# Output store path and cross-batch waits of the FFN half reworked: completion wait moved to the sync engine, waits trimmed on the vector and tensor engines

A Trainium2 kernel in raw Bass, reviewed for correctness before it was run.

## The reference

~~~python
import numpy as np
import jax
import jax.numpy as jnp
def _softmax(x, axis=-1):
    return jax.nn.softmax(x, axis=axis)
def _gelu(x):
    return jax.nn.gelu(x, approximate=True)
def _silu(x):
    return jax.nn.silu(x)
def _sigmoid(x):
    return jax.nn.sigmoid(x)
def _layernorm(x, axis=-1, eps=1e-05):
    m = jnp.mean(x, axis=axis, keepdims=True)
    v = jnp.var(x, axis=axis, keepdims=True)
    return (x - m) / jnp.sqrt(v + eps)
def _scatter_add(tgt, idx, src, axis=0):
    return tgt.at[idx].add(src)
def _segment_sum(src, seg, n):
    return jax.ops.segment_sum(src, seg, n)
kernel_name = 'mk_flamingo_gated_d1_seqx_r8_118798'
def setup_inputs(seed: int=0):
    np.random.seed(seed)
    _w = jnp.asarray
    def _rec_inputs():
        import jax
        import jax.numpy as jnp
        _rk = jax.random.key(seed)
        x = -0.0002928 + 1 * jax.random.normal(jax.random.fold_in(_rk, 1), (16, 128, 256), jnp.float32)
        _lenS = 128 - jax.random.randint(jax.random.fold_in(_rk, 7), (16,), 0, max(1, 128 // 4) + 1, jnp.int32)
        _lenS2 = 128 - jax.random.randint(jax.random.fold_in(_rk, 8), (16,), 0, max(1, 128 // 4) + 1, jnp.int32)
        _ctx_2048P = jax.random.normal(jax.random.fold_in(_rk, 11), (16, 16, 256), jnp.float32)
        _ctx_2048c = jax.random.dirichlet(jax.random.fold_in(_rk, 511), 0.3 * jnp.ones((16,), jnp.float32), (16, 128))
        _ctx_2048t = jnp.einsum('bsk,bkd->bsd', _ctx_2048c, _ctx_2048P)
        _ctx_2048t = _ctx_2048t * jax.lax.rsqrt(jnp.mean(jnp.square(_ctx_2048t)) + 1e-12) * 0.953939
        ctx_2048 = -1.39393e-06 + 0.999914 * (_ctx_2048t + 0.3 * jax.random.normal(jax.random.fold_in(_rk, 611), (16, 128, 256), jnp.float32))
        _g = jax.random.normal(jax.random.fold_in(_rk, 9001), (2, 1), jnp.float32)
        _g = jnp.sign(_g) * jnp.maximum(jnp.abs(_g), 1.0) + (_g == 0) * 1.0
        g_xattn = _g[0]
        g_ffn = _g[1]
        return (x, ctx_2048, g_xattn, g_ffn)
    x, ctx_2048, g_xattn, g_ffn = _rec_inputs()
    def _L0_xattn_setup():
        import jax, jax.numpy as jnp
        import numpy as np
        HID = 256
        H = 32
        HK = 8
        G = H // HK
        D = HID // H
        T = 128
        W_ATT = 32
        W_SSM = 64
        def _heads(x, n):
            B, Tt, _ = x.shape
            return x.reshape(B, Tt, n, D).transpose(0, 2, 1, 3)
        def _attend(q, k, v):
            pos = jnp.arange(T)
            rel = pos[None, :] - pos[:, None]
            slopes = jnp.power(2.0, -8.0 * jnp.arange(H, dtype=jnp.float32) / H)
            alibi = slopes[:, None, None] * rel.astype(jnp.float32)
            bias = jnp.concatenate([alibi, alibi], axis=-1)
            delta = -rel
            ssm_mask = (delta >= 0) & (delta < W_SSM)
            att_mask = (delta >= 0) & (delta < W_ATT)
            mask = jnp.concatenate([ssm_mask, att_mask], axis=-1)
            scores = jnp.einsum('bhqd,bhkd->bhqk', q, k) / np.sqrt(D).astype(np.float32)
            scores = scores + bias[None]
            scores = jnp.where(mask[None, None], scores, -jnp.inf)
            wei = jax.nn.softmax(scores, axis=-1)
            return jnp.einsum('bhqk,bhkd->bhqd', wei, v)
        key = jax.random.key(seed)
        ks = jax.random.split(key, 8)
        s = lambda fan_in: 1.0 / np.sqrt(fan_in)
        return {'hidden_states': jax.random.normal(ks[0], (2, T, HID), jnp.float32), 'ssm_states': jax.random.normal(ks[1], (2, T, HID), jnp.float32), 'Wq': jax.random.normal(ks[2], (2 * HID, HID), jnp.float32) * s(2 * HID), 'Wk': jax.random.normal(ks[3], (HID, HK * D), jnp.float32) * s(HID), 'Wv': jax.random.normal(ks[4], (HID, HK * D), jnp.float32) * s(HID), 'Wsk': jax.random.normal(ks[5], (HID, HK * D), jnp.float32) * s(HID), 'Wsv': jax.random.normal(ks[6], (HID, HK * D), jnp.float32) * s(HID), 'Wo': jax.random.normal(ks[7], (HID, HID), jnp.float32) * s(HID)}
    _L0_xattn_all = _L0_xattn_setup()
    _L0_xattn_in = {k: v for k, v in _L0_xattn_all.items() if k in ('Wq', 'Wk', 'Wv', 'Wsk', 'Wsv', 'Wo')}
    del _L0_xattn_all
    def _L0_ffn_setup():
        import jax, jax.numpy as jnp
        import numpy as np
        B, T, D = (2, 128, 256)
        H, K, DK = (4, 8, 64)
        E = 2048
        NK = 128
        key = jax.random.key(seed)
        k1, k2, k3, k4, k5 = jax.random.split(key, 5)
        x = jax.random.normal(k1, (B, T, D), dtype=jnp.float32)
        Wq = jax.random.normal(k2, (D, 2 * H * DK), dtype=jnp.float32) * 0.02
        keys = jax.random.normal(k3, (H, NK, 2, DK), dtype=jnp.float32) * 0.02
        e_down = jax.random.normal(k4, (E, D), dtype=jnp.float32) * 0.01
        e_up = jax.random.normal(k5, (E, D), dtype=jnp.float32) * 0.01
        return {'x': x, 'Wq': Wq, 'keys': keys, 'e_down': e_down, 'e_up': e_up}
    _L0_ffn_all = _L0_ffn_setup()
    _L0_ffn_in = {k: v for k, v in _L0_ffn_all.items() if k in ('Wq', 'keys', 'e_down', 'e_up')}
    del _L0_ffn_all
    return {'x': x, 'ctx_2048': ctx_2048, 'g_xattn': g_xattn, 'g_ffn': g_ffn, 'L0_xattn_Wq': _L0_xattn_in['Wq'], 'L0_xattn_Wk': _L0_xattn_in['Wk'], 'L0_xattn_Wv': _L0_xattn_in['Wv'], 'L0_xattn_Wsk': _L0_xattn_in['Wsk'], 'L0_xattn_Wsv': _L0_xattn_in['Wsv'], 'L0_xattn_Wo': _L0_xattn_in['Wo'], 'L0_ffn_Wq': _L0_ffn_in['Wq'], 'L0_ffn_keys': _L0_ffn_in['keys'], 'L0_ffn_e_down': _L0_ffn_in['e_down'], 'L0_ffn_e_up': _L0_ffn_in['e_up']}
def reference(x, ctx_2048, g_xattn, g_ffn, L0_xattn_Wq, L0_xattn_Wk, L0_xattn_Wv, L0_xattn_Wsk, L0_xattn_Wsv, L0_xattn_Wo, L0_ffn_Wq, L0_ffn_keys, L0_ffn_e_down, L0_ffn_e_up):
    import jax
    import jax.numpy as jnp
    def _L0_xattn_ref(hidden_states, ssm_states, Wq, Wk, Wv, Wsk, Wsv, Wo):
        import jax, jax.numpy as jnp
        import numpy as np
        HID = 256
        H = 32
        HK = 8
        G = H // HK
        D = HID // H
        T = 128
        W_ATT = 32
        W_SSM = 64
        def _heads(x, n):
            B, Tt, _ = x.shape
            return x.reshape(B, Tt, n, D).transpose(0, 2, 1, 3)
        def _attend(q, k, v):
            pos = jnp.arange(T)
            rel = pos[None, :] - pos[:, None]
            slopes = jnp.power(2.0, -8.0 * jnp.arange(H, dtype=jnp.float32) / H)
            alibi = slopes[:, None, None] * rel.astype(jnp.float32)
            bias = jnp.concatenate([alibi, alibi], axis=-1)
            delta = -rel
            ssm_mask = (delta >= 0) & (delta < W_SSM)
            att_mask = (delta >= 0) & (delta < W_ATT)
            mask = jnp.concatenate([ssm_mask, att_mask], axis=-1)
            scores = jnp.einsum('bhqd,bhkd->bhqk', q, k) / np.sqrt(D).astype(np.float32)
            scores = scores + bias[None]
            scores = jnp.where(mask[None, None], scores, -jnp.inf)
            wei = jax.nn.softmax(scores, axis=-1)
            return jnp.einsum('bhqk,bhkd->bhqd', wei, v)
        B = hidden_states.shape[0]
        q = _heads(jnp.concatenate([ssm_states, hidden_states], axis=-1) @ Wq, H)
        k = _heads(hidden_states @ Wk, HK)
        v = _heads(hidden_states @ Wv, HK)
        ssm_k = _heads(ssm_states @ Wsk, HK)
        ssm_v = _heads(ssm_states @ Wsv, HK)
        rep = lambda x: jnp.repeat(x, G, axis=1)
        kcat = jnp.concatenate([rep(ssm_k), rep(k)], axis=2)
        vcat = jnp.concatenate([rep(ssm_v), rep(v)], axis=2)
        o = _attend(q, kcat, vcat)
        o = o.transpose(0, 2, 1, 3).reshape(B, T, HID)
        return o @ Wo
    def _L0_ffn_ref(x, Wq, keys, e_down, e_up):
        import jax, jax.numpy as jnp
        import numpy as np
        B, T, D = (2, 128, 256)
        H, K, DK = (4, 8, 64)
        E = 2048
        NK = 128
        b, t, d = x.shape
        q = (x @ Wq).reshape(b, t, H, 2, DK)
        q1, q2 = (q[..., 0, :], q[..., 1, :])
        sim1 = jnp.einsum('bthd,hkd->bthk', q1, keys[:, :, 0, :])
        sim2 = jnp.einsum('bthd,hkd->bthk', q2, keys[:, :, 1, :])
        s1, i1 = jax.lax.top_k(sim1, K)
        s2, i2 = jax.lax.top_k(sim2, K)
        all_scores = (s1[..., :, None] + s2[..., None, :]).reshape(b, t, H, K * K)
        all_indices = (i1[..., :, None] * NK + i2[..., None, :]).reshape(b, t, H, K * K)
        final_scores, pk_idx = jax.lax.top_k(all_scores, K)
        final_indices = jnp.take_along_axis(all_indices, pk_idx, axis=-1)
        w_down = e_down[final_indices]
        w_up = e_up[final_indices]
        hidden = jnp.einsum('btd,bthkd->bthk', x, w_down)
        hidden = jax.nn.silu(hidden)
        hidden = hidden * jax.nn.relu(final_scores)
        out = jnp.einsum('bthk,bthkd->btd', hidden, w_up)
        return out
    x = x + jnp.tanh(g_xattn[0]) * _L0_xattn_ref(_layernorm(x, axis=-1), ctx_2048, L0_xattn_Wq, L0_xattn_Wk, L0_xattn_Wv, L0_xattn_Wsk, L0_xattn_Wsv, L0_xattn_Wo)
    x = x + jnp.tanh(g_ffn[0]) * _L0_ffn_ref(_layernorm(x, axis=-1), L0_ffn_Wq, L0_ffn_keys, L0_ffn_e_down, L0_ffn_e_up)
    return x
_drawn_inputs = setup_inputs
def setup_inputs(seed=0):
    import zlib
    import numpy as np
    out = dict(_drawn_inputs(seed))
    spreads = {}
    factors = {'L0_ffn_Wq': 8.0, 'L0_ffn_keys': 8.0, 'L0_ffn_e_down': 8.0, 'L0_ffn_e_up': 8.0}
    for name, (base, spread) in spreads.items():
        noise = np.random.default_rng([zlib.crc32(name.encode()), seed]).standard_normal(out[name].shape)
        drawn = base * np.exp(spread * noise) if base else spread * noise
        out[name] = jnp.asarray(drawn.astype(out[name].dtype))
    for name, factor in factors.items():
        out[name] = (out[name] * factor).astype(out[name].dtype)
    return out
~~~

## The kernel before

This version passed the check below.

~~~python
from contextlib import ExitStack
import numpy as np
import concourse.bass as bass
from concourse import mybir
F32 = mybir.dt.float32
BF16 = mybir.dt.bfloat16
U32 = mybir.dt.uint32
ALU = mybir.AluOpType
ACT = mybir.ActivationFunctionType
AX_X = mybir.AxisListType.X
B, T, HID = 16, 128, 256
KC = HID // 128
NH, NKV, D = 32, 8, 8
NP = NH // 2
W_SSM, W_ATT = 64, 32
QB = 64
K1, K2, K3 = 128, 128, 96
KALL = K1 + K2 + K3
A3_LO = T - K3
Q_PART = [0, 0, 0, 1, 1, 2]
K_PART = [0, 1, 2, 0, 1, 0]
R_QK = len(Q_PART) * D
R_ALIBI, N_ALIBI = R_QK, 3
R_MASK = R_ALIBI + N_ALIBI
R_MAX, N_MAX = R_MASK + QB, 2
ROWS = R_MAX + N_MAX
MASKED = -1e30
FH, FK, DK, NK, E = 4, 8, 64, 128, 2048
NI1 = E // NK
NPICK = FH * FK
NG = T // 4
EPS = 1e-5
STORES = 5 * 16
QK_DMAS = len(Q_PART) * 2 * 16
M_DMAS = N_MAX * 16
NFILL = 12
def program(nc, x, ctx_t, g, wq, wk, wv, wsk, wsv, wo, fwq, keys_t, down_t, up,
            c_ident, c_krows, c_qrows, c_iota2, c_iota1, c_ranks, out):
    st = ExitStack()
    with st:
        def sb(name, shape, dt=F32):
            return st.enter_context(nc.sbuf_tensor(name, shape, dt))
        def ps(name):
            return st.enter_context(nc.psum_tensor(name, [128, 512], F32))
        def sem(name):
            return st.enter_context(nc.semaphore(name))
        wq_sb = sb("wq_sb", [128, 2 * KC, HID])
        wk_sb = sb("wk_sb", [128, 2, KC, NKV * D])
        wv_sb = sb("wv_sb", [128, 2, KC, NKV * D])
        wo_sb = sb("wo_sb", [128, 2, HID])
        fwq_sb = sb("fwq_sb", [128, KC, 2 * FH * DK])
        keys_sb = sb("keys_sb", [128, FH, NK])
        down_sb = sb("down_sb", [128, KC, E])
        up_sb = sb("up_sb", [128, NI1, HID])
        ident = sb("ident", [128, 128])
        iota2 = sb("iota2", [128, NK, NG], BF16)
        iota1 = sb("iota1", [128, 4, NI1, NG], BF16)
        ranks = sb("ranks", [128, FK])
        gates = sb("gates", [128, 2])
        half_neg = sb("half_neg", [128, 1])
        x_in = sb("x_in", [128, HID])
        x_res = sb("x_res", [128, HID])
        ctx_sb = sb("ctx_sb", [128, KC, T])
        stats = sb("stats", [128, 6])
        mv = sb("mv", [128, 2])
        var_eps = sb("var_eps", [128, 1])
        rstd = sb("rstd", [128, 1])
        xn = sb("xn", [128, HID])
        xn_t = sb("xn_t", [128, KC, T])
        qk_parts = sb("qk_parts", [128, 3, 3 * T], BF16)
        qk_rest = sb("qk_rest", [128, 3 * T])
        q_op = sb("q_op", [ROWS, NP, 2, 2 * QB], BF16)
        k_op = sb("k_op", [ROWS, NKV, KALL], BF16)
        v_sb = sb("v_sb", [128, 3, NKV, D + 1])
        m_neg = sb("m_neg", [128, NP, 2])
        mt_parts = sb("mt_parts", [2 * NP, N_MAX, 128], BF16)
        probs = sb("probs", [128, 2, 3, 512])
        rden = sb("rden", [128, 2 * NP])
        o_norm = sb("o_norm", [128, 2 * NP, D])
        o_t = sb("o_t", [128, 2, T])
        x2 = sb("x2", [128, HID])
        stats2 = sb("stats2", [128, 6])
        mv2 = sb("mv2", [128, 2])
        var_eps2 = sb("var_eps2", [128, 1])
        rstd2 = sb("rstd2", [128, 1])
        xn2 = sb("xn2", [128, HID])
        xn2_t = sb("xn2_t", [128, KC, T])
        fq_t = sb("fq_t", [128, FH, T])
        sims = sb("sims", [128, 2, FH, NK])
        top_s = sb("top_s", [128, 2, FH, FK])
        top_i = sb("top_i", [128, 2, FH, FK], U32)
        top_if = sb("top_if", [128, 2 * FH, FK])
        pair_s = sb("pair_s", [128, FH, FK, FK])
        fin_s = sb("fin_s", [128, FH, FK])
        fin_i = sb("fin_i", [128, NPICK], U32)
        rank12 = sb("rank12", [128, 2, NPICK], U32)
        hot_r = sb("hot_r", [128, 2 * NPICK, FK])
        val_r = sb("val_r", [128, 2 * NPICK, FK])
        pick_i = sb("pick_i", [128, 2, NPICK])
        beyond = sb("beyond", [128, NPICK])
        picks = sb("picks", [128, 3, NPICK])
        picks_t = sb("picks_t", [128, 3, NG])
        ib = sb("ib", [128, 2, NG], BF16)
        w_parts = sb("w_parts", [128, 3, NG], BF16)
        w_rest = sb("w_rest", [128, NG])
        hot2 = sb("hot2", [128, NK, NG], BF16)
        hot1 = sb("hot1", [128, 4 * NI1, NG], BF16)
        w_hot1 = sb("w_hot1", [128, 3, 4 * NI1, NG], BF16)
        th = sb("th", [128, 2, 512])
        hs = sb("hs", [128, NI1, T])
        act_t = sb("act_t", [128, NI1, T])
        y = sb("y", [128, HID])
        q_scratch = nc.dram_tensor("q_scratch", (3, D, NP, 2 * T), BF16, kind="Internal").ap()
        k_scratch = nc.dram_tensor("k_scratch", (3, D, NKV, KALL), BF16, kind="Internal").ap()
        score_ps = [ps("score_ps0"), ps("score_ps1")]
        o_ps = ps("o_ps")
        att_ps = ps("att_ps")
        h_ps = [ps("h_ps0"), ps("h_ps1")]
        c_ps = ps("c_ps")
        ffn_ps = ps("ffn_ps")
        coef_ps = [c_ps, h_ps[0], h_ps[1], c_ps]
        att_w_loaded = sem("att_w_loaded")
        ffn_w_loaded = sem("ffn_w_loaded")
        up_loaded = sem("up_loaded")
        x_loaded = sem("x_loaded")
        ctx_loaded = sem("ctx_loaded")
        res_loaded = sem("res_loaded")
        parts_stored = sem("parts_stored")
        operands_loaded = sem("operands_loaded")
        max_loaded = sem("max_loaded")
        out_stored = sem("out_stored")
        setup_done = sem("setup_done")
        wq_scaled = sem("wq_scaled")
        gates_ready = sem("gates_ready")
        var_ready = sem("var_ready")
        rstd_ready = sem("rstd_ready")
        xn_ready = sem("xn_ready")
        xn_transposed = sem("xn_transposed")
        xn_t_ready = sem("xn_t_ready")
        qk_projected = sem("qk_projected")
        v_projected = sem("v_projected")
        v_ready = sem("v_ready")
        first_v_ready = sem("first_v_ready")
        hi_ready = sem("hi_ready")
        rest_ready = sem("rest_ready")
        mid_ready = sem("mid_ready")
        parts_ready = sem("parts_ready")
        max_filled = sem("max_filled")
        max_taken = sem("max_taken")
        max_transposed = sem("max_transposed")
        max_split = sem("max_split")
        scores_filled = sem("scores_filled")
        exp_done = sem("exp_done")
        pv_done = sem("pv_done")
        o_normed = sem("o_normed")
        o_transposed = sem("o_transposed")
        o_t_ready = sem("o_t_ready")
        wo_done = sem("wo_done")
        x2_ready = sem("x2_ready")
        var2_ready = sem("var2_ready")
        rstd2_ready = sem("rstd2_ready")
        xn2_ready = sem("xn2_ready")
        xn2_transposed = sem("xn2_transposed")
        xn2_t_ready = sem("xn2_t_ready")
        fq_projected = sem("fq_projected")
        fq_t_ready = sem("fq_t_ready")
        sims_filled = sem("sims_filled")
        sims_ready = sem("sims_ready")
        hot2_ready = sem("hot2_ready")
        hot1_ready = sem("hot1_ready")
        h_filled = sem("h_filled")
        tanh_done = sem("tanh_done")
        hs_ready = sem("hs_ready")
        coef_filled = sem("coef_filled")
        act_ready = sem("act_ready")
        up_done = sem("up_done")
        y_ready = sem("y_ready")
        dve_step = sem("dve_step")
        block = st.enter_context(nc.Block())
        @block.sync
        def _(sp):
            def load(dst, src, s):
                sp.dma_start(dst, src).then_inc(s, 16)
            load(x_in[:, :], x[0, :, :], x_loaded)
            load(ctx_sb[:, :, :], ctx_t[0, :, :, :], ctx_loaded)
            load(ident[:, :], c_ident[:, :], att_w_loaded)
            load(wq_sb[:, :, :], wq.rearrange("(k p) n -> p k n", p=128), att_w_loaded)
            for a, (kk, vv) in enumerate(((wsk, wsv), (wk, wv))):
                load(wk_sb[:, a], kk.rearrange("(k p) n -> p k n", p=128), att_w_loaded)
                load(wv_sb[:, a], vv.rearrange("(k p) n -> p k n", p=128), att_w_loaded)
            load(k_op[R_ALIBI:ROWS, :, :], c_krows[:, :, :], att_w_loaded)
            load(q_op[R_ALIBI:R_MAX, :, :, :], c_qrows[:, :, :, :], att_w_loaded)
            load(wo_sb[:, :, :], wo[:, :, :], att_w_loaded)
            load(gates[:, :], g[:, :], att_w_loaded)
            def operands(i):
                sp.wait_ge(parts_ready, i + 1)
                load(q_scratch.rearrange("a d n t -> (d n) a t"), qk_parts[:, :, 0:2 * T], parts_stored)
                for a, lo, n, at in ((0, 0, QB, 0), (1, 0, QB, QB), (0, 0, T, K1), (1, A3_LO, K3, K1 + K2)):
                    load(k_scratch[:, :, :, at:at + n].rearrange("a d n t -> (d n) a t"),
                         qk_parts[64 * a:64 * a + 64, :, 2 * T + lo:2 * T + lo + n], parts_stored)
                sp.wait_ge(parts_stored, STORES * (i + 1))
                for r, (pq, pk) in enumerate(zip(Q_PART, K_PART)):
                    rows = slice(D * r, D * r + D)
                    load(q_op[rows, :, :, :].rearrange("r p b t -> r (p b t)"), q_scratch[pq].rearrange("d n t -> d (n t)"), operands_loaded)
                    load(k_op[rows, :, :].rearrange("r n t -> r (n t)"), k_scratch[pk].rearrange("d n t -> d (n t)"), operands_loaded)
            def prefetch(i):
                sp.wait_ge(xn_ready, i)
                load(x_in[:, :], x[i, :, :], x_loaded)
                sp.wait_ge(v_projected, i)
                load(ctx_sb[:, :, :], ctx_t[i, :, :, :], ctx_loaded)
            def residual(i):
                sp.wait_ge(x2_ready, i)
                load(x_res[:, :], x[i, :, :], res_loaded)
            def maxima(i):
                sp.wait_ge(max_split, i + 1)
                for part in range(N_MAX):
                    row = R_MAX + part
                    load(q_op[row:row + 1, :, :, :].rearrange("r p b t -> r (p b) t"), mt_parts[:, part, :], max_loaded)
            def store(j):
                sp.wait_ge(y_ready, j + 1)
                sp.dma_start(out[j, :, :], y[:, :]).then_inc(out_stored, 16)
            operands(0)
            load(fwq_sb[:, :, :], fwq.rearrange("(k p) n -> p k n", p=128), ffn_w_loaded)
            load(keys_sb[:, :, :], keys_t[:, :, :], ffn_w_loaded)
            load(ranks[:, :], c_ranks[:, :], ffn_w_loaded)
            prefetch(1)
            load(x_res[:, :], x[0, :, :], res_loaded)
            load(down_sb[:, :, :], down_t.rearrange("(k p) n -> p k n", p=128), ffn_w_loaded)
            load(iota2[:, :, :], c_iota2[:, :, :], ffn_w_loaded)
            load(iota1[:, :, :, :], c_iota1[:, :, :, :], ffn_w_loaded)
            maxima(0)
            load(up_sb[:, :, :], up.rearrange("(a p) n -> p a n", p=128), up_loaded)
            with sp.Fori(1, B - 1) as i:
                operands(i)
                prefetch(i + 1)
                residual(i)
                maxima(i)
                store(i - 1)
            operands(B - 1)
            residual(B - 1)
            maxima(B - 1)
            store(B - 2)
            store(B - 1)
            sp.wait_ge(out_stored, 16 * B)
        @block.gpsimd
        def _(pool):
            pool.memset(half_neg[:, :], -0.5).then_inc(setup_done, 1)
            pool.memset(v_sb[:, :, :, D:D + 1], 1.0).then_inc(setup_done, 1)
            pool.wait_ge(setup_done, 1)
            def norm1(i):
                pool.wait_ge(var_ready, i + 1)
                pool.tensor_tensor(rstd[:, :], var_eps[:, :], half_neg[:, :], ALU.pow).then_inc(rstd_ready, 1)
            def norm2(i):
                pool.wait_ge(var2_ready, i + 1)
                pool.tensor_tensor(rstd2[:, :], var_eps2[:, :], half_neg[:, :], ALU.pow).then_inc(rstd2_ready, 1)
            norm1(0)
            norm2(0)
            with pool.Fori(1, B) as i:
                norm1(i)
                norm2(i)
        @block.scalar
        def _(act):
            act.wait_ge(att_w_loaded, 10 * 16)
            nc.scalar.mul(wq_sb[:, :, :], wq_sb[:, :, :], float(D) ** -0.5).then_inc(wq_scaled, 1)
            nc.scalar.activation(gates[:, :], gates[:, :], ACT.Tanh).then_inc(gates_ready, 1)
            act.wait_ge(setup_done, 2)
            def att_head(i):
                act.wait_ge(xn_transposed, i + 1)
                nc.scalar.copy(xn_t[:, :, :], att_ps[:, 0:KC * T].rearrange("p (k t) -> p k t", t=T)).then_inc(xn_t_ready, 1)
            def att_parts(i):
                act.wait_ge(qk_projected, i + 1)
                act.wait_ge(parts_stored, STORES * i)
                blocks = "p (h b q) -> p b h q"
                nc.scalar.copy(qk_parts[:, 0, 0:2 * T].rearrange("p (b h q) -> p b h q", b=2, h=2),
                               score_ps[0][:, 0:2 * T].rearrange(blocks, h=2, b=2))
                nc.scalar.copy(qk_parts[:, 0, 2 * T:3 * T], score_ps[0][:, 2 * T:3 * T]).then_inc(hi_ready, 1)
                act.wait_ge(v_projected, i + 1)
                v = score_ps[1][:, 0:3 * NKV * D].rearrange("p (n h d) -> p n h d", n=3, d=D)
                nc.scalar.copy(v_sb[:, 1, :, 0:D], v[:, 1])
                nc.scalar.copy(v_sb[0:K3, 2, :, 0:D], v[0:K3, 2]).then_inc(v_ready, 1)
                act.wait_ge(rest_ready, i + 1)
                nc.scalar.copy(qk_parts[:, 1, :], qk_rest[:, :]).then_inc(mid_ready, 1)
            def ffn_head(j):
                act.wait_ge(xn2_transposed, j + 1)
                nc.scalar.copy(xn2_t[:, :, :], ffn_ps[:, 0:KC * T].rearrange("p (k t) -> p k t", t=T)).then_inc(xn2_t_ready, 1)
            def ffn_sims(j):
                act.wait_ge(fq_projected, j + 1)
                nc.scalar.copy(fq_t[:, :, :], c_ps[:, :].rearrange("p (h t) -> p h t", t=T)).then_inc(fq_t_ready, 1)
                act.wait_ge(sims_filled, j + 1)
                for half in range(2):
                    nc.scalar.copy(sims[:, half], h_ps[half][:, :].rearrange("p (h n) -> p h n", n=NK)).then_inc(sims_ready, 1)
            def tanhs(j):
                for c in range(4):
                    act.wait_ge(h_filled, 4 * j + c + 1)
                    nc.scalar.activation(th[:, c % 2, :], h_ps[c % 2][:, :], ACT.Tanh, scale=0.5).then_inc(tanh_done, 1)
            def exps(i):
                for c in range(4):
                    act.wait_ge(pv_done, 4 * i + c - 1 if c else 4 * i)
                    for s in range(3):
                        n = 3 * c + s
                        keys = K3 if s == 2 else 128
                        act.wait_ge(scores_filled, NFILL * i + n + 1)
                        nc.scalar.activation(probs[0:keys, c % 2, s, :], score_ps[n % 2][0:keys, :], ACT.Exp).then_inc(exp_done, 1)
            def att_tail(i):
                act.wait_ge(o_transposed, i + 1)
                src = att_ps[:, 0:2 * 128].rearrange("p (b h q) -> p h b q", b=2, h=2)
                nc.scalar.copy(o_t[:, :, :].rearrange("p h (b q) -> p h b q", b=2), src).then_inc(o_t_ready, 1)
            att_head(0)
            att_parts(0)
            exps(0)
            att_tail(0)
            with act.Fori(1, B) as i:
                att_head(i)
                ffn_head(i - 1)
                att_parts(i)
                ffn_sims(i - 1)
                tanhs(i - 1)
                exps(i)
                att_tail(i)
            ffn_head(B - 1)
            ffn_sims(B - 1)
            tanhs(B - 1)
        @block.vector
        def _(dve):
            v = nc.vector
            steps = {"n": 0}
            def link(ins):
                steps["n"] += 1
                ins.then_inc(dve_step, 1)
                dve.wait_ge(dve_step, steps["n"])
            def restart():
                dve.sem_clear(dve_step)
                steps["n"] = 0
            def norm(src, stats, mv, var_eps, rstd, xn, var_sem, rstd_sem, i):
                link(v.bn_stats(stats[:, :], src))
                link(v.bn_aggr(mv[:, :], stats[:, :]))
                v.tensor_scalar_add(var_eps[:, :], mv[:, 1:2], EPS).then_inc(var_sem, 1)
                dve.wait_ge(rstd_sem, i + 1)
                return v.tensor_scalar(xn[:, :], src, mv[:, 0:1], rstd[:, 0:1], ALU.subtract, ALU.mult)
            def att_head(i):
                dve.wait_ge(x_loaded, 16 * i + 16)
                dve.wait_ge(xn_transposed, i)
                norm(x_in[:, :], stats, mv, var_eps, rstd, xn, var_ready, rstd_ready, i).then_inc(xn_ready, 1)
            def att_parts(i):
                dve.wait_ge(hi_ready, i + 1)
                blocks, put = "p (h b q) -> p b h q", "p (b h q) -> p b h q"
                v.tensor_tensor(qk_rest[:, 0:2 * T].rearrange(put, b=2, h=2), score_ps[0][:, 0:2 * T].rearrange(blocks, h=2, b=2),
                                qk_parts[:, 0, 0:2 * T].rearrange(put, b=2, h=2), ALU.subtract)
                v.tensor_tensor(qk_rest[:, 2 * T:3 * T], score_ps[0][:, 2 * T:3 * T], qk_parts[:, 0, 2 * T:3 * T],
                                ALU.subtract).then_inc(rest_ready, 1)
                dve.wait_ge(mid_ready, i + 1)
                v.tensor_tensor(qk_parts[:, 2, :], qk_rest[:, :], qk_parts[:, 1, :], ALU.subtract).then_inc(parts_ready, 1)
            def first_v(upper):
                r = slice(64 * upper, 64 * upper + 64)
                src = score_ps[1][r, (1 - upper) * NKV * D:(2 - upper) * NKV * D]
                v.tensor_copy(v_sb[r, 0, :, 0:D], src.rearrange("p (h d) -> p h d", d=D)).then_inc(first_v_ready, 1)
            def top(j, att):
                for half in range(2):
                    dve.wait_ge(sims_ready, 2 * j + half + 1)
                    if att:
                        first_v(half)
                    for h in range(FH):
                        last = v.max(top_s[:, half, h], sims[:, half, h])
                link(last)
                for half in range(2):
                    for h in range(FH):
                        last = v.max_index(top_i[:, half, h], top_s[:, half, h], sims[:, half, h])
                link(v.tensor_tensor(pair_s[:, :, :, :], top_s[:, 0].unsqueeze(3).broadcast_to([128, FH, FK, FK]),
                                     top_s[:, 1].unsqueeze(2).broadcast_to([128, FH, FK, FK]), ALU.add))
                v.tensor_copy(top_if[:, :, :], top_i[:, :, :, :].rearrange("p a h k -> p (a h) k"))
                for h in range(FH):
                    last = v.max(fin_s[:, h], pair_s[:, h].rearrange("p a b -> p (a b)"))
                link(last)
                for h in range(FH):
                    last = v.max_index(fin_i[:, h * FK:(h + 1) * FK], fin_s[:, h], pair_s[:, h].rearrange("p a b -> p (a b)"))
                link(last)
                v.tensor_scalar(rank12[:, 0, :], fin_i[:, :], 3, None, ALU.logical_shift_right)
                link(v.tensor_scalar(rank12[:, 1, :], fin_i[:, :], FK - 1, None, ALU.bitwise_and))
                link(v.tensor_tensor(hot_r[:, :, :],
                                     rank12[:, :, :].rearrange("p a n -> p (a n)").unsqueeze(2).broadcast_to([128, 2 * NPICK, FK]),
                                     ranks[:, :].unsqueeze(1).broadcast_to([128, 2 * NPICK, FK]), ALU.is_equal))
                link(v.tensor_tensor(val_r[:, :, :].rearrange("p (a k) r -> p a k r", k=FK),
                                     hot_r[:, :, :].rearrange("p (a k) r -> p a k r", k=FK),
                                     top_if[:, :, :].unsqueeze(2).broadcast_to([128, 2 * FH, FK, FK]), ALU.mult))
                link(v.tensor_reduce(pick_i[:, :, :].rearrange("p a n -> p (a n)"), val_r[:, :, :], AX_X, ALU.add))
                v.tensor_scalar(beyond[:, :], pick_i[:, 0, :], float(NI1), float(NK - 1), ALU.is_ge, ALU.mult)
                v.tensor_scalar(picks[:, 0, :], pick_i[:, 0, :], float(NI1 - 1), None, ALU.min)
                link(v.tensor_scalar(picks[:, 2, :], fin_s[:, :, :].rearrange("p h k -> p (h k)"), 0.0, 0.5, ALU.max, ALU.mult))
                link(v.tensor_tensor(picks[:, 1, :], pick_i[:, 1, :], beyond[:, :], ALU.max))
                link(v.transpose(picks_t[:, :, :].rearrange("p a g -> p (a g)"), picks[:, :, :].rearrange("p a n -> p (a n)")))
                v.tensor_copy(ib[:, :, :], picks_t[:, 0:2, :])
                link(v.tensor_copy(w_parts[:, 0, :], picks_t[:, 2, :]))
                link(v.tensor_tensor(w_rest[:, :], picks_t[:, 2, :], w_parts[:, 0, :], ALU.subtract))
                v.tensor_tensor(hot2[:, :, :], iota2[:, :, :], ib[:, 1, :].unsqueeze(1).broadcast_to([128, NK, NG]),
                                ALU.is_equal).then_inc(hot2_ready, 1)
                link(v.tensor_copy(w_parts[:, 1, :], w_rest[:, :]))
                v.tensor_tensor(hot1[:, :, :], iota1[:, :, :, :].rearrange("p j a g -> p (j a) g"),
                                ib[:, 0, :].unsqueeze(1).broadcast_to([128, 4 * NI1, NG]), ALU.is_equal)
                link(v.tensor_tensor(w_parts[:, 2, :], w_rest[:, :], w_parts[:, 1, :], ALU.subtract))
                for part in range(3):
                    v.tensor_tensor(w_hot1[:, part], hot1[:, :, :],
                                    w_parts[:, part, :].unsqueeze(1).broadcast_to([128, 4 * NI1, NG]), ALU.mult).then_inc(hot1_ready, 1)
            def hidden(j, c):
                dve.wait_ge(tanh_done, 4 * j + c + 1)
                v.scalar_tensor_tensor(out=hs[:, 4 * c:4 * c + 4, :].rearrange("p a t -> p (a t)"), in0=th[:, c % 2, :],
                                       scalar=1.0, in1=h_ps[c % 2][:, :], op0=ALU.add, op1=ALU.mult).then_inc(hs_ready, 1)
            def maxima(i, n):
                dve.wait_ge(max_filled, NFILL * i + n + 1)
                bank = score_ps[n % 2]
                if n < 4:
                    dst, src = m_neg[:, 4 * n:4 * n + 4, 0], bank[:, :].rearrange("p (a k) -> p a k", k=K1)
                else:
                    m = n - 4
                    dst = m_neg[:, 2 * m:2 * m + 2, 1]
                    src = bank[:, 0:2 * (K2 + K3)].rearrange("p (a k) -> p a k", k=K2 + K3)
                v.tensor_reduce(dst, src, AX_X, ALU.max, negate=True).then_inc(max_taken, 1)
            def max_parts(i):
                dve.wait_ge(max_transposed, i + 1)
                dve.wait_ge(max_loaded, M_DMAS * i)
                mt = att_ps[0:2 * NP, 2 * T:3 * T]
                link(v.tensor_copy(mt_parts[:, 0, :], mt))
                v.tensor_tensor(mt_parts[:, 1, :], mt, mt_parts[:, 0, :], ALU.subtract).then_inc(max_split, 1)
            def activations(j):
                for c in range(4):
                    dve.wait_ge(coef_filled, 4 * j + c + 1)
                    if c == 0:
                        dve.wait_ge(hs_ready, 4 * j + 4)
                    gs = slice(c * 8, c * 8 + 8)
                    view = "p a (j g) -> p g j a"
                    v.tensor_tensor(act_t[:, :, :].rearrange(view, j=4)[:, gs],
                                    coef_ps[c][:, :].rearrange("p (g j a) -> p g j a", j=4, a=NI1),
                                    hs[:, :, :].rearrange(view, j=4)[:, gs], ALU.mult).then_inc(act_ready, 1)
            def ffn_tail(j):
                dve.wait_ge(up_done, j + 1)
                dve.wait_ge(out_stored, 16 * j)
                v.scalar_tensor_tensor(out=y[:, :], in0=ffn_ps[:, HID:2 * HID], scalar=gates[:, 1:2], in1=x2[:, :],
                                       op0=ALU.mult, op1=ALU.add).then_inc(y_ready, 1)
            def att_tail(i):
                dve.wait_ge(pv_done, 4 * i + 4)
                o = o_ps[:, 0:2 * NP * (D + 1)].rearrange("p (n d) -> p n d", d=D + 1)
                link(v.reciprocal(rden[:, :], o[:, :, D]))
                v.tensor_tensor(o_norm[:, :, :], o[:, :, 0:D], rden[:, :].unsqueeze(2).broadcast_to([128, 2 * NP, D]),
                                ALU.mult).then_inc(o_normed, 1)
                dve.wait_ge(wo_done, i + 1)
                dve.wait_ge(res_loaded, 16 * i + 16)
                v.scalar_tensor_tensor(out=x2[:, :], in0=att_ps[:, HID:2 * HID], scalar=gates[:, 0:1], in1=x_res[:, :],
                                       op0=ALU.mult, op1=ALU.add).then_inc(x2_ready, 1)
                dve.wait_ge(x2_ready, i + 1)
                dve.wait_ge(xn2_transposed, i)
                norm(x2[:, :], stats2, mv2, var_eps2, rstd2, xn2, var2_ready, rstd2_ready, i).then_inc(xn2_ready, 1)
            def batch(i, att, ffn):
                j = i - 1
                if att:
                    att_head(i)
                    att_parts(i)
                    dve.wait_ge(v_projected, i + 1)
                    if not ffn:
                        first_v(0)
                        first_v(1)
                if ffn:
                    top(j, att)
                for c in range(4):
                    if ffn:
                        hidden(j, c)
                    if att:
                        for n in range(3 * c, 3 * c + 3):
                            maxima(i, n)
                if att:
                    max_parts(i)
                if ffn:
                    activations(j)
                    ffn_tail(j)
                if att:
                    att_tail(i)
            dve.wait_ge(gates_ready, 1)
            batch(0, True, False)
            with dve.Fori(1, B) as i:
                restart()
                dve.wait_ge(ffn_w_loaded, 6 * 16)
                batch(i, True, True)
            restart()
            batch(B, False, True)
        @block.tensor
        def _(pe):
            mm = nc.tensor.matmul
            def att_head(i):
                pe.wait_ge(xn_ready, i + 1)
                pe.wait_ge(o_t_ready, i)
                for k in range(KC):
                    last = nc.tensor.transpose(att_ps[:, k * T:(k + 1) * T], xn[:, k * 128:(k + 1) * 128], ident[:, :])
                last.then_inc(xn_transposed, 1)
            def ffn_head(j):
                pe.wait_ge(xn2_ready, j + 1)
                for k in range(KC):
                    last = nc.tensor.transpose(ffn_ps[:, k * T:(k + 1) * T], xn2[:, k * 128:(k + 1) * 128], ident[:, :])
                last.then_inc(xn2_transposed, 1)
            def project(i):
                pe.wait_ge(ctx_loaded, 16 * i + 16)
                pe.wait_ge(xn_t_ready, i + 1)
                pe.wait_ge(exp_done, NFILL * i)
                src = [ctx_sb, xn_t]
                for c in range(2):
                    for k in range(2 * KC):
                        mm(score_ps[0][:, c * T:(c + 1) * T], wq_sb[:, k, c * 128:(c + 1) * 128],
                           src[k // KC][:, k % KC, :], start=(k == 0), stop=(k == 2 * KC - 1))
                for a in range(2):
                    for k in range(KC):
                        last = mm(score_ps[0][64 * a:64 * a + 64, 2 * T:3 * T], wk_sb[:, a, k, :], src[a][:, k, :],
                                  start=(k == 0), stop=(k == KC - 1))
                last.then_inc(qk_projected, 1)
                n = NKV * D
                for slot, a, rows, lo, m in ((0, 1, 64, 0, 64), (1, 0, 0, 0, T), (2, 1, 0, A3_LO, K3)):
                    for k in range(KC):
                        last = mm(score_ps[1][rows:rows + m, slot * n:(slot + 1) * n], src[a][:, k, lo:lo + m],
                                  wv_sb[:, a, k, :], start=(k == 0), stop=(k == KC - 1))
                last.then_inc(v_projected, 1)
            def sub_keys(j):
                pe.wait_ge(xn2_t_ready, j + 1)
                pe.wait_ge(act_ready, 4 * j)
                for h in range(FH):
                    for k in range(KC):
                        last = mm(c_ps[:, h * T:(h + 1) * T], fwq_sb[:, k, h * 128:(h + 1) * 128], xn2_t[:, k, :],
                                  start=(k == 0), stop=(k == KC - 1))
                last.then_inc(fq_projected, 1)
                pe.wait_ge(fq_t_ready, j + 1)
                for h in range(FH):
                    for half in range(2):
                        r = slice(64 * half, 64 * half + 64)
                        last = mm(h_ps[half][:, h * NK:(h + 1) * NK], fq_t[r, h, :], keys_sb[r, h, :], start=True, stop=True)
                last.then_inc(sims_filled, 1)
            def hidden(j, c):
                if c < 2:
                    pe.wait_ge(sims_ready, 2 * j + c + 1)
                else:
                    pe.wait_ge(hs_ready, 4 * j + c - 1)
                for a in range(4):
                    for k in range(KC):
                        at = (4 * c + a) * NK
                        last = mm(h_ps[c % 2][:, a * T:(a + 1) * T], down_sb[:, k, at:at + NK], xn2_t[:, k, :],
                                  start=(k == 0), stop=(k == KC - 1))
                last.then_inc(h_filled, 1)
            def max_scores(i, n):
                if n == 0:
                    pe.wait_ge(operands_loaded, QK_DMAS * (i + 1))
                    pe.wait_ge(rest_ready, i + 1)
                elif n == 1:
                    pe.wait_ge(v_ready, i + 1)
                    pe.wait_ge(first_v_ready, 2 * i + 2)
                else:
                    pe.wait_ge(max_taken, NFILL * i + n - 1)
                qb = 0 if n < 4 else 1
                pairs = range(4 * n, 4 * n + 4) if n < 4 else range(2 * (n - 4), 2 * (n - 4) + 2)
                lo, width = (0, K1) if qb == 0 else (K1, K2 + K3)
                for at, p in enumerate(pairs):
                    last = mm(score_ps[n % 2][:, at * width:(at + 1) * width],
                              q_op[0:R_MAX, p, qb, :],
                              k_op[0:R_MAX, p // 2, lo:lo + width], start=True, stop=True)
                last.then_inc(max_filled, 1)
            def transpose_max(i):
                pe.wait_ge(max_taken, NFILL * i + NFILL)
                pe.wait_ge(x2_ready, i)
                nc.tensor.transpose(att_ps[0:2 * NP, 2 * T:3 * T], m_neg[:, :, :].rearrange("p n b -> p (n b)"),
                                    ident[:, :]).then_inc(max_transposed, 1)
            def coefficients(j, c):
                if c == 0:
                    pe.wait_ge(hot2_ready, j + 1)
                    pe.wait_ge(hot1_ready, 3 * j + 3)
                elif c < 3:
                    pe.wait_ge(hs_ready, 4 * j + 2 + c)
                else:
                    pe.wait_ge(act_ready, 4 * j + 1)
                for gi in range(8):
                    gg = 8 * c + gi
                    for part in range(3):
                        last = mm(coef_ps[c][:, gi * 64:(gi + 1) * 64], hot2[:, :, gg], w_hot1[:, part, :, gg],
                                  start=(part == 0), stop=(part == 2))
                last.then_inc(coef_filled, 1)
            def scores(i, c, s):
                n = 3 * c + s
                if n == 0:
                    pe.wait_ge(max_loaded, M_DMAS * (i + 1))
                if n >= 2:
                    pe.wait_ge(exp_done, NFILL * i + n - 1)
                bank = score_ps[n % 2]
                for at in range(2):
                    kv = 2 * c + (at if s == 2 else s)
                    tile = 2 if s == 2 else at
                    qb = 0 if tile == 0 else 1
                    lo, keys = ((0, K1), (K1, K2), (K1 + K2, K3))[tile]
                    last = mm(bank[0:keys, at * 256:(at + 1) * 256], k_op[:, kv, lo:lo + keys],
                              q_op[:, 2 * kv:2 * kv + 2, qb, :], start=True, stop=True)
                last.then_inc(scores_filled, 1)
            def times_v(i, c):
                pe.wait_ge(exp_done, NFILL * i + 3 * c + 3)
                if c == 0:
                    pe.wait_ge(o_normed, i)
                for h in range(2):
                    kv = 2 * c + h
                    for pair in range(2):
                        p = 2 * kv + pair
                        cols = slice(pair * 128, pair * 128 + 128)
                        cols2 = slice(256 + pair * 128, 256 + pair * 128 + 128)
                        cols3 = slice(h * 256 + pair * 128, h * 256 + pair * 128 + 128)
                        w = D + 1
                        o0, o1 = o_ps[:, p * w:(p + 1) * w], o_ps[:, (NP + p) * w:(NP + p + 1) * w]
                        mm(o0, probs[:, c % 2, h, cols], v_sb[:, 0, kv, :], start=True, stop=True)
                        mm(o1, probs[:, c % 2, h, cols2], v_sb[:, 1, kv, :], start=True, stop=False)
                        last = mm(o1, probs[0:K3, c % 2, 2, cols3], v_sb[0:K3, 2, kv, :], start=False, stop=True)
                last.then_inc(pv_done, 1)
            def up_project(j, a):
                if a == 0:
                    pe.wait_ge(act_ready, 4 * j + 4)
                    pe.wait_ge(y_ready, j)
                last = mm(ffn_ps[:, HID:2 * HID], act_t[:, a, :], up_sb[:, a, :], start=(a == 0), stop=(a == NI1 - 1))
                if a == NI1 - 1:
                    last.then_inc(up_done, 1)
            def att_tail(i):
                pe.wait_ge(o_normed, i + 1)
                for qb in range(2):
                    last = nc.tensor.transpose(att_ps[:, qb * 128:(qb + 1) * 128],
                                               o_norm[:, qb * NP:(qb + 1) * NP, :].rearrange("p n d -> p (n d)"), ident[:, :])
                last.then_inc(o_transposed, 1)
                pe.wait_ge(o_t_ready, i + 1)
                for h in range(2):
                    last = mm(att_ps[:, HID:2 * HID], o_t[:, h, :], wo_sb[:, h, :], start=(h == 0), stop=(h == 1))
                last.then_inc(wo_done, 1)
            def batch(i, att, ffn):
                j = i - 1
                if att:
                    att_head(i)
                if ffn:
                    ffn_head(j)
                if att:
                    project(i)
                if ffn:
                    sub_keys(j)
                for c in range(4):
                    if ffn:
                        hidden(j, c)
                    if att:
                        for n in range(3 * c, 3 * c + 3):
                            max_scores(i, n)
                if att:
                    transpose_max(i)
                if ffn:
                    for c in range(4):
                        coefficients(j, c)
                for c in range(4):
                    if att:
                        for s in range(3):
                            scores(i, c, s)
                    if ffn:
                        for a in range(4 * c, 4 * c + 4):
                            up_project(j, a)
                    if att and c:
                        times_v(i, c - 1)
                if att:
                    times_v(i, 3)
                    att_tail(i)
            pe.wait_ge(att_w_loaded, 10 * 16)
            pe.wait_ge(wq_scaled, 1)
            pe.wait_ge(setup_done, 2)
            batch(0, True, False)
            pe.wait_ge(ffn_w_loaded, 6 * 16)
            pe.wait_ge(up_loaded, 16)
            with pe.Fori(1, B) as i:
                batch(i, True, True)
            batch(B, False, True)
def constants():
    import ml_dtypes
    bf = ml_dtypes.bfloat16
    keys = np.concatenate([np.arange(QB), np.arange(QB), np.arange(T), np.arange(A3_LO, T)])
    window = np.concatenate([np.full(QB, W_SSM), np.full(QB, W_ATT), np.full(K2, W_SSM), np.full(K3, W_ATT)])
    first = np.concatenate([np.zeros(K1), np.full(K2 + K3, QB)])
    delta = first[None, :] + np.arange(QB)[:, None] - keys[None, :]
    krows = np.concatenate([
        np.broadcast_to(keys, (N_ALIBI, KALL)),
        np.where((delta >= 0) & (delta < window[None, :]), 0.0, MASKED),
        np.ones((N_MAX, KALL)),
    ])
    krows = np.broadcast_to(krows[:, None, :], (ROWS - R_ALIBI, NKV, KALL)).astype(bf)
    slope = np.power(np.float32(2.0), (-8.0 * np.arange(NH, dtype=np.float32) / NH).astype(np.float32)).astype(np.float32)
    rest, parts = slope, []
    for _ in range(N_ALIBI):
        parts.append(rest.astype(bf))
        rest = rest - parts[-1].astype(np.float32)
    qrows = np.zeros((R_MAX - R_ALIBI, NP, 2, 2, QB), bf)
    qrows[:N_ALIBI] = np.stack(parts).reshape(N_ALIBI, NP, 1, 2, 1)
    qrows[N_ALIBI:] = np.eye(QB)[:, None, None, None, :]
    qrows = qrows.reshape(R_MAX - R_ALIBI, NP, 2, 2 * QB)
    iota2 = np.broadcast_to(np.arange(NK)[None, :, None], (128, NK, NG)).astype(bf)
    own = np.arange(128)[:, None] // 32 == np.arange(4)[None, :]
    iota1 = np.where(own[:, :, None], np.arange(NI1)[None, None, :], -1)
    iota1 = np.broadcast_to(iota1[..., None], (128, 4, NI1, NG)).astype(bf)
    return {
        "c_ident": np.eye(128, dtype=np.float32), "c_krows": krows, "c_qrows": qrows,
        "c_iota2": iota2, "c_iota1": iota1,
        "c_ranks": np.broadcast_to(np.arange(FK, dtype=np.float32), (128, FK)),
    }
def kernel(x, ctx_2048, g_xattn, g_ffn, L0_xattn_Wq, L0_xattn_Wk, L0_xattn_Wv, L0_xattn_Wsk, L0_xattn_Wsv,
           L0_xattn_Wo, L0_ffn_Wq, L0_ffn_keys, L0_ffn_e_down, L0_ffn_e_up):
    import concourse.bacc as bacc
    from concourse.bass_utils import run_bass_kernel_spmd
    a = np.asarray
    arrays = {
        "x": a(x),
        "ctx_t": a(ctx_2048).transpose(0, 2, 1).reshape(B, KC, 128, T).transpose(0, 2, 1, 3),
        "g": np.broadcast_to(np.concatenate([a(g_xattn), a(g_ffn)]), (128, 2)),
        "wq": a(L0_xattn_Wq).reshape(2 * HID, NP, 2, D).transpose(0, 2, 3, 1).reshape(2 * HID, HID),
        "wk": a(L0_xattn_Wk).reshape(HID, NKV, D).transpose(0, 2, 1).reshape(HID, NKV * D),
        "wv": a(L0_xattn_Wv),
        "wsk": a(L0_xattn_Wsk).reshape(HID, NKV, D).transpose(0, 2, 1).reshape(HID, NKV * D),
        "wsv": a(L0_xattn_Wsv),
        "wo": a(L0_xattn_Wo).reshape(NP, 2, D, HID).transpose(0, 2, 1, 3).reshape(128, 2, HID),
        "fwq": a(L0_ffn_Wq),
        "keys_t": a(L0_ffn_keys).transpose(2, 3, 0, 1).reshape(2 * DK, FH, NK),
        "down_t": a(L0_ffn_e_down).T, "up": a(L0_ffn_e_up),
        **constants(),
    }
    nc = bacc.Bacc("TRN2", target_bir_lowering=False, num_devices=1)
    aps = []
    for name, v in arrays.items():
        arrays[name] = v = np.ascontiguousarray(v)
        aps.append(nc.dram_tensor(name, v.shape, mybir.dt.from_np(v.dtype), kind="ExternalInput").ap())
    aps.append(nc.dram_tensor("out", (B, T, HID), F32, kind="ExternalOutput").ap())
    program(nc, *aps)
    r = run_bass_kernel_spmd(nc, [arrays], core_ids=[0])
    return r.results[0]["out"]
~~~

## The change

The store of each batch now finishes on the sync engine: `store(j)` issues the DMA and waits for its own completion before the queue moves on. The vector engine then need not wait on `out_stored` before it refills `y`, because the later operand loads are issued behind that wait and the vector engine depends on them. Two tensor-engine waits, `act_ready` in `sub_keys` and `y_ready` in `up_project`, are dropped because other waits in the same stream already cover them. The aim is fewer waits on the busy engines with the same ordering.

~~~diff
--- before.py
+++ after.py
@@ -218,8 +218,9 @@
                     load(q_op[row:row + 1, :, :, :].rearrange("r p b t -> r (p b) t"), mt_parts[:, part, :], max_loaded)
             def store(j):
                 sp.wait_ge(y_ready, j + 1)
                 sp.dma_start(out[j, :, :], y[:, :]).then_inc(out_stored, 16)
+                sp.wait_ge(out_stored, 16 * j + 16)
             operands(0)
             load(fwq_sb[:, :, :], fwq.rearrange("(k p) n -> p k n", p=128), ffn_w_loaded)
             load(keys_sb[:, :, :], keys_t[:, :, :], ffn_w_loaded)
             load(ranks[:, :], c_ranks[:, :], ffn_w_loaded)
@@ -240,9 +241,8 @@
             residual(B - 1)
             maxima(B - 1)
             store(B - 2)
             store(B - 1)
-            sp.wait_ge(out_stored, 16 * B)
         @block.gpsimd
         def _(pool):
             pool.memset(half_neg[:, :], -0.5).then_inc(setup_done, 1)
             pool.memset(v_sb[:, :, :, D:D + 1], 1.0).then_inc(setup_done, 1)
@@ -431,9 +431,8 @@
                                     coef_ps[c][:, :].rearrange("p (g j a) -> p g j a", j=4, a=NI1),
                                     hs[:, :, :].rearrange(view, j=4)[:, gs], ALU.mult).then_inc(act_ready, 1)
             def ffn_tail(j):
                 dve.wait_ge(up_done, j + 1)
-                dve.wait_ge(out_stored, 16 * j)
                 v.scalar_tensor_tensor(out=y[:, :], in0=ffn_ps[:, HID:2 * HID], scalar=gates[:, 1:2], in1=x2[:, :],
                                        op0=ALU.mult, op1=ALU.add).then_inc(y_ready, 1)
             def att_tail(i):
                 dve.wait_ge(pv_done, 4 * i + 4)
@@ -515,9 +514,8 @@
                                   wv_sb[:, a, k, :], start=(k == 0), stop=(k == KC - 1))
                 last.then_inc(v_projected, 1)
             def sub_keys(j):
                 pe.wait_ge(xn2_t_ready, j + 1)
-                pe.wait_ge(act_ready, 4 * j)
                 for h in range(FH):
                     for k in range(KC):
                         last = mm(c_ps[:, h * T:(h + 1) * T], fwq_sb[:, k, h * 128:(h + 1) * 128], xn2_t[:, k, :],
                                   start=(k == 0), stop=(k == KC - 1))
@@ -609,9 +607,8 @@
                 last.then_inc(pv_done, 1)
             def up_project(j, a):
                 if a == 0:
                     pe.wait_ge(act_ready, 4 * j + 4)
-                    pe.wait_ge(y_ready, j)
                 last = mm(ffn_ps[:, HID:2 * HID], act_t[:, a, :], up_sb[:, a, :], start=(a == 0), stop=(a == NI1 - 1))
                 if a == NI1 - 1:
                     last.then_inc(up_done, 1)
             def att_tail(i):
~~~

## The check

The check is the build for the chip, then a run in the instruction-level simulator with its race detector on. The run must end, and the outputs must be finite and agree with the reference within bounds. The ways it can end:

A. it passes
B. a data race: two accesses to the same memory (SBUF, PSUM or DRAM) that nothing orders, a PSUM bank conflict among them
C. a semaphore race: a wait that different increments can meet, or an increment or clear that is not ordered with a wait and can change what the wait sees
D. deadlock or hang: instructions wait on each other for ever, whether the build finds the cycle, the simulator stops, or the run times out
E. NaN or inf turns up in an output or on the way
F. wrong values: finite, but they differ from the reference by more than the check allows
G. a read of memory that was never written or still holds another tile's data, or an access out of bounds
H. the build refuses the kernel: no space, an operand or instruction that the hardware rules do not allow, or a check of the builder such as low-precision accumulation
I. the chip stops the program with an error

## The review, before the run

Four waits are removed and one is added. For each removed wait, the question is which other path carries the same order on every trip, including the peeled first and last batches.

**`sub_keys`, `act_ready >= 4*j` removed.** It protected `c_ps`, which `activations(j-1)` reads as `coef_ps[0]` and `coef_ps[3]`, and the `h_ps` banks. In the previous batch PE ran `up_project(j-1, 0)`, which waits `act_ready, 4 * j + 4` with j-1, that is 4j. This is the same value in the same PE stream, so the removed wait was redundant. For j=0 it was zero. Safe.

**`up_project`, `y_ready >= j` removed.** It protected `ffn_ps[:, HID:2*HID]`, read by `ffn_tail(j-1)`. `up_project(j, 0)` still waits `act_ready` 4j+4. Those increments come from DVE instructions behind `ffn_tail(j-1)`, and the engine completes in order, as `link(last)` over groups of `v.max` already assumes. Independently, `ffn_head(j)` waits `xn2_ready` j+1, raised by `att_tail(j)`, which follows `ffn_tail(j-1)` in batch j. That also covers the bank shared with the `xn2` transposes. Safe.

**Final `out_stored, 16 * B` removed.** `store(B-1)` now ends with a wait for 16·15+16 = 256, the same value. Only one store is in flight when SP waits, so no partial counts mix. Safe.

**Deadlock.** SP blocks only on a DMA already issued, and that DMA waits for nothing. `y_ready` is reached as before. No cycle is added.

**`ffn_tail`, `out_stored >= 16*j` removed.** `y` has a single buffer. DVE writes it in `ffn_tail(j)` and the DMA of `store(j-1)` reads it. A DMA's read is known to be finished through its completion semaphore (the Trainium skill, "DMA: Bandwidth & Descriptors"). DVE no longer waits on that semaphore, so the order must come through SP.

In the steady state, SP trip i ends with `store(i-1)` and its wait for 16·i.
- SP then issues `operands(i+1)`.
- PE's `max_scores(i+1, 0)` waits `operands_loaded, QK_DMAS * (i + 1)` for batch i+1, that is 192·(i+2).
- DVE's `maxima(i+1, 0)` waits `max_filled`.
- `ffn_tail(i)` comes later in the same DVE batch.

So the write for j=i follows the read of `store(i-1)`. This holds for i = 1..14, since `operands(15)` stands after the SP loop, behind `store(13)`. `ffn_tail(0)` has no predecessor.

The last write is different. `ffn_tail(15)` runs in `batch(B, False, True)` and must follow the read of `store(14)`. SP's tail is `operands(15)`, `residual(15)`, `maxima(15)`, `store(B - 2)`, `store(B - 1)`. After the wait inside `store(14)`, SP only waits `y_ready` 16 and stores again. It loads nothing that another engine waits for.

The DVE waits in that batch are `sims_ready`, `tanh_done`, `coef_filled`, `hs_ready`, `up_done` and its own `dve_step`. They trace back through PE and ACT to `xn2_ready` 16. Behind that lie `res_loaded` 256 and `max_loaded`, from DMAs issued before `store(14)`. With `att` false, neither `operands_loaded` nor `max_filled` is used. `store(14)` itself starts from `y_ready` 15, and nothing returns from its completion to DVE.

The DMA read of `y` by `store(14)` and the DVE write of `y` by `ffn_tail(15)` are therefore unordered. In time the DMA probably ends long before, because a whole FFN batch lies between, so values would likely be right. A detector that follows semaphore order should still report it.

Shapes, indices, dtypes, numerics and first writes are untouched. `dve_step` and its clear are unchanged.

The place to trust least is `y` between `store(B - 2)` and the drain batch.

A 0.10, B 0.85, C 0.02, D 0.01, E 0.003, F 0.01, G 0.003, H 0.002, I 0.002.

Forecast: B

## The result

The version failed with a data race.

~~~text
RaceCondition: Single-core race (core 0)
WRITE(y) without proper synchronization with prior op READ(y) that updates out_stored to 240, but this WRITE only waited on out_stored >= 224. The prior op is SDMA packets on HWDGE queue of SP (qSPDynamicHW) engines 0,1,2,3,4,5,6,7,8,9,10,11,12,13,14,15 (#383 on engine 0).
Prior Instruction I-183 :  SP DMACopy wait:S[y_ready]>=15 out=[dt.float32@out_set+458752:[[256, 128], [1, 256]]] in=[dt.float32@y_set:[[256, 128], [1, 256]]] queue=qSPDynamicHW mode=Copy oob_is_err=True cce_op=AluOpType.bypass single_packet=False ant_dge_precooked=True  update:S[out_stored]+=16
Current Instruction I-739 : DVE TensorScalarPtr wait:S[up_done]>=16 out=[dt.float32@y_set:[[256, 128], [1, 256]]] in=[dt.float32@ffn_ps_set+256:[[512, 128], [1, 256]], dt.float32@gates_set+1:[[2, 128], [1, 1]], dt.float32@x2_set:[[256, 128], [1, 256]]] op0=AluOpType.mult reverse0=False op1=AluOpType.add reverse1=False apply_transpose=False is_tensor_scalar_addr=False is_scalar_tensor_tensor=True is_tensor_tensor_scan=False negate_second_output=False  update:S[y_ready]++1
~~~

## The repair

A later version passed the same check. Against the failing version:

~~~diff
--- before.py
+++ after.py
@@ -233,10 +233,10 @@
             load(up_sb[:, :, :], up.rearrange("(a p) n -> p a n", p=128), up_loaded)
             with sp.Fori(1, B - 1) as i:
                 operands(i)
-                prefetch(i + 1)
                 residual(i)
                 maxima(i)
                 store(i - 1)
+                prefetch(i + 1)
             operands(B - 1)
             residual(B - 1)
             maxima(B - 1)
@@ -468,6 +468,8 @@
                     max_parts(i)
                 if ffn:
                     activations(j)
+                    if not att:
+                        dve.wait_ge(out_stored, 16 * j)
                     ffn_tail(j)
                 if att:
                     att_tail(i)
~~~

## Which parts matter

Each of these was run through the same check:

- only the part of the repair at lines 236 to 236 (from `prefetch(i + 1)`) of the failing version: deadlocked ("DeadlockException: Deadlock detected! / simulate(): machine quiescent with 9 timeline(s) still parked — deadlock: /   core 0 I-106: parked on SemWait { wait: SyncWait { sync_type: semaphore, id: 125, ant_name: Some("parts_ready"), wait_mode: sem_ge_reg, wait_value: None, wait_reg: Some("SP_tmp_103") }, receive_overhead_ns: 0 }")
- only the part of the repair at lines 240 to 240 (from `operands(B - 1)`) of the failing version: failed with a data race ("RaceCondition: Single-core race (core 0) / READ(x_in) without proper synchronization with prior op WRITE(x_in) that updates x_loaded to 64, but this READ only waited on x_loaded >= 48. The prior op is SDMA packets on HWDGE queue of SP (qSPDynamicHW) engines 0,1,2,3,4,5,6,7,8,9,10,11,12,13,14,15 (#64 on engine 0). / Prior Instruction I-157 :  SP DMACopy wait:S[xn_ready]>=R[SP_tmp_103] out=[dt.float32@x_in_set:[[256, 128], [1, 256]], R64[SP_bcreg0_lo:SP_bcreg0_hi]] in=[dt.float32@x_set:R[SP_tmp_129][[256, 128], [1, 256]], R64[SP_bcreg0_lo:SP_bcreg0_hi]] qu")
- only the part of the repair at lines 471 to 471 (from `ffn_tail(j)`) of the failing version: passed the check

## Why

`y` is a single buffer. DVE writes it in `ffn_tail(j)` and the DMA of `store(j)` reads it. The change removed `dve.wait_ge(out_stored, 16 * j)` from `ffn_tail`. It put `sp.wait_ge(out_stored, 16 * j + 16)` at the end of `store`. After that, DVE learns that a store has finished only if SP does something after its wait that DVE later depends on.

**Inside the loop that path exists.** SP trip i ends with `store(i - 1)` and its wait for 16·i. SP then issues `operands(i + 1)`. PE waits for those loads with `pe.wait_ge(operands_loaded, QK_DMAS * (i + 1))`, taken for the next batch. DVE waits for PE's `max_filled` before it reaches `ffn_tail(i)`. The SP loop runs i = 1..14, and its last store is `store(13)`, which waits for 224. `operands(B - 1)` follows it and carries that 224 to DVE.

**After the loop the path ends.** SP runs `operands(B - 1)`, `residual(B - 1)`, `maxima(B - 1)`, `store(B - 2)` and `store(B - 1)`. The wait for 240 ends `store(14)`. The only thing after it is `store(15)`, which itself waits for DVE's `y_ready`. DVE's last call, `batch(B, False, True)`, has `att` false, so it takes no `max_filled` or other attention wait. Its FFN waits go back through PE and ACT to work whose loads were issued before `store(14)`.

**The message matches by number.** The prior instruction waits `S[y_ready]>=15` and raises `out_stored` to 240, so it is `store(14)`. The current one waits `S[up_done]>=16`, so it is `ffn_tail(15)`. Its known value of 224 agrees with `store(13)`. The tool does not print the route by which 224 arrived; the route above is read from the code.

**What cures it.** The lines `if not att:` and `dve.wait_ge(out_stored, 16 * j)` cure it. In the drain batch j is 15, so DVE waits for 240, the full count of `store(14)`. `store(15)` cannot add to that count early, because it waits for the `y_ready` that this write raises. This is a real order between the DMA's read and the write. That part alone passed the check. The same run leaves the other two removed waits, on `act_ready` and `y_ready`, out, so neither was at fault under this check.

**What has nothing to do with it.** Moving `prefetch(i + 1)` below `store(i - 1)` does not touch the fault. The last prefetch, `prefetch(15)`, still precedes `store(14)`. The move is one edit in two parts, and each part alone breaks something else:

- With only the deletion, `x_in` is loaded twice in all, which gives `x_loaded` 32. In DVE code order `att_head` precedes `att_parts`. By count `att_head(2)` waits for 48 for ever, so `att_parts(2)` never raises `parts_ready` to 3. SP in `operands(2)` waits for that 3. The printed line shows SP parked on `parts_ready`; the trip is a count from the code.
- With only the addition, `x[2]` is loaded twice in the first trip, raising `x_loaded` to 48 and then 64. `att_head(2)` reads `x_in` after 48, so nothing orders that read against the second load. The message shows those two numbers.

The whole move without the DVE wait was not run. By the code it would still race on `y` in the drain batch. The evidence also does not show whether `out` ever received wrong bytes, since the detector judges order and not values.

## On a chip

The hazard is real on a chip: the completion semaphore shows that a DMA has finished (the Trainium skill, "DMA: Bandwidth & Descriptors"), and DVE does not depend on it here, so a late `store(14)` could send part of batch 15's result to `out[14]`. The code puts most of an FFN batch between the store's issue and the overwrite, so harm is unlikely in ordinary timing, but no chip run is shown.

## The review in hindsight

The review was right in letter, buffer and trip. The deciding step was to leave the steady state and trace the peeled last batch separately: "It loads nothing that another engine waits for." It then listed the waits of `batch(B, False, True)` and found that none leads back to the completion of `store(14)`.

It also closed the loop trips with the `operands` to `max_filled` chain, and the two other removed waits. The run with only the DVE wait restored in the drain batch agrees with both. It did not work out the 224 that the write still inherits from `store(13)`, but its chain implies it. No real flaw.

## What to carry to other kernels

When a wait is moved from the engine that reuses a buffer to the engine that issues the DMA, check that after its wait the issuing engine does something that the reuser, directly or through other engines, waits for before the reuse. Trace that return path for the first and last peeled batches as well as for the loop, because a drain batch may drop the very waits that carried it. If the path is missing there, check that the reuser itself waits for the DMA's full completion count in that batch, and that no other DMA in flight can add to the same semaphore early. A moved load is one edit: here its deletion alone and its addition alone each changed the semaphore counts and broke the kernel in another way.
